# A change to a kernel

A Trainium2 kernel in raw Bass. Each change is traced through the code before it is run; then its result is given, and at the end why.

## The inputs

The reference program's inputs, by name, type and shape:

~~~text
L0_attn_x: float32 [4, 1024, 256]
L0_attn_Wq: float32 [256, 256]
L0_attn_bq: float32 [256]
L0_attn_Wk: float32 [256, 64]
L0_attn_bk: float32 [64]
L0_attn_Wv: float32 [256, 64]
L0_attn_bv: float32 [64]
L0_attn_Wc: float32 [64, 64]
L0_attn_We: float32 [64, 64]
L0_attn_Wo: float32 [256, 256]
L0_attn_bo: float32 [256]
L0_attn_gamma: float32 [256]
L0_attn_beta: float32 [256]
L0_ffn_W_r: float32 [256, 256]
L0_ffn_W_k: float32 [256, 256]
L0_ffn_W_v: float32 [256, 256]
L0_ffn_mu_r: float32 [256]
L0_ffn_mu_k: float32 [256]
~~~

## The kernel

This version passes the check below. Parts that the changes do not touch are left out, as marked.

~~~python
from contextlib import ExitStack
import numpy as np
import concourse.bass as bass
from concourse import mybir
P = 128
ALU = mybir.AluOpType
ACT = mybir.ActivationFunctionType
F32 = mybir.dt.float32
F32R = mybir.dt.float32r
AX_X = mybir.AxisListType.X
LN_EPS = 1e-5
DEN_EPS = 1e-6
def build(nc, x, wq, bq, wk, bk, wv, bv, wc, we, wo, bo, gamma, beta, w_r, w_k, w_v, mu_r, mu_k, out):
    NB, S, D = x.shape
    NC = S // P
    KD = D // P
    G, HD = 4, 16
    KV = G * HD
    HALF = P // 2
    T = NB * P
    XBUF, SLOTS = 3, 6
    assert D == 256 and NB == 4 and KV == wk.shape[1] and NC >= 4
    def chunk_at(dram, n):
        return dram[:, n * P:(n + 1) * P, :].rearrange("b t d -> t b d")
    with ExitStack() as ctx:
        def sb(name, *shape):
            return ctx.enter_context(nc.sbuf_tensor(name, [P, *shape], F32))
        def pair(name, *shape):
            return [sb(f"{name}{i}", *shape) for i in range(2)]
        def sem(name):
            return ctx.enter_context(nc.semaphore(name))
        def bank(name, *shape):
            return ctx.enter_context(nc.psum_tensor(name, [P, *shape], F32))
        def flat(t):
            names = "abcd"[:len(t.shape) - 1]
            return t[:] if len(names) == 1 else t[:].rearrange(f"p {' '.join(names)} -> p ({' '.join(names)})")
        def view(t, start, *shape):
            part = flat(t)[:, start:start + int(np.prod(shape))]
            names = "abcd"[:len(shape)]
            return part.rearrange(f"p ({' '.join(names)}) -> p {' '.join(names)}", **dict(zip(names, shape)))
        ps_z = bank("ps_z", G, 512)
        ps_y = bank("ps_y", 512)
        x0, x1, x2 = bank("ps_x0", 512), bank("ps_x1", 512), bank("ps_x2", 512)
# ... lines 44 to 65 left out
        eq, qf = sb("eq", 2, T), pair("qf", 2, T)
        kb, ek, kf = sb("kb", NB, KV), sb("ek", NB, KV), sb("kf", NB, G, 2, HD)
        v_half, v_pad = sb("v_half", NB, 2, KV), pair("v_pad", NB, 2, G, 2, HD)
        kfT = pair("kfT", 2 * NB, 2, HALF)
        ksum = pair("ksum", NB, P)
        prod = eq
        rden, rden_bc = sb("rden", P), pair("rden_bc", NB, 2, P)
# ... lines 73 to 76 left out
        ka_p, wv_p = ([ctx.enter_context(nc.sbuf_tensor(f"{name}_{part}", [P, *shape], F32R)) for part in ("high", "low")]
                      for name, shape in (("ka", (2, T)), ("wv", (KD, D))))
        s_kd = sem("kf_doubled")
        aT_p, wq_p = ([ctx.enter_context(nc.sbuf_tensor(f"{name}_{part}", [P, *shape], F32R)) for part in ("high", "low")]
                      for name, shape in (("aT", (KD, T)), ("wq", (KD, 2, P))))
        wr_p = [ctx.enter_context(nc.sbuf_tensor(f"wr_{part}", [P, KD, D], F32R)) for part in ("high", "low")]
        xr_p = [ctx.enter_context(nc.sbuf_tensor(f"xr_{part}", [P, KD, T], F32R)) for part in ("high", "low")]
# ... lines 84 to 87 left out
        stats1, mv1, rstd1 = sb("stats1", NB, 6), sb("mv1", NB, 2), sb("rstd1", NB)
        neg_mean1, nbias1 = sb("neg_mean1", NB), sb("nbias1", NB)
        s_nb1, s_n1 = sem("nbias1_ready"), sem("y_scaled")
# ... lines 91 to 95 left out
        wq_in = view(xr, KD * D, KD, D)
        wkvT, bkv_lhs = view(k_act, 0, 2, D), view(k_act, 2 * D, 2, P)
        wk_in, wv_in = view(k_act, 2 * D + 2 * P, KD, KV), view(k_act, 2 * D + 2 * P + KD * KV, KD, KV)
        c_in, bias_in = sem("compression_weights_in"), sem("kv_biases_in")
        kv_in, q_in, ffn_w_in, rows_in = sem("kv_weights_in"), sem("q_weights_in"), sem("ffn_weights_in"), sem("rows_in")
        wq_ready, out_stored, x_loaded = sem("wq_ready"), [sem(f"out_stored{i}") for i in range(2)], [sem(f"x_loaded{i}") for i in range(XBUF)]
        pool_link, pool_const, dve_const, bias_lhs = sem("pool_link"), sem("pool_const"), sem("dve_const"), sem("bias_lhs")
        prep_ps, prep_sb, ffn_w_ps, ffn_w_sb = sem("prep_ps"), sem("prep_sb"), sem("ffn_weights_ps"), sem("ffn_weights_ready")
        s_st0, s_rs0, s_nb0, s_a, s_xb, s_ab = (
            sem("stats0_done"), sem("rstd0_done"), sem("nbias0_ready"), sem("a_ready"), sem("xbeta_ready"), sem("abo_ready"))
        s_aT_ps, s_aT, s_q_ps, s_nq, s_eq, s_qf = (
            sem("aT_ps"), sem("aT_ready"), sem("q_ps"), sem("negq"), sem("expq"), sem("qf_ready"))
        s_kv_ps, s_kv, s_ek, s_nk, s_kf, s_vh, s_vp = (
            sem("kv_ps"), sem("kv_ready"), sem("expk"), sem("negk"), sem("kf_ready"), sem("v_half_ready"), sem("v_heads_ready"))
        s_kT_ps, s_kT, s_ks, s_dS_ps, s_tail, s_state = (
            sem("kT_ps"), sem("kT_ready"), sem("ksum_ready"), sem("dstate_ps"), sem("tail_ready"), sem("state_ready"))
        s_prod, s_den_ps, s_rden, s_rb_ps, s_rb = (
            sem("prod_ready"), sem("den_ps"), sem("rden_ready"), sem("rdenbc_ps"), sem("rdenbc_ready"))
        s_sc, s_pr, s_o, s_oT = sem("scores_ps"), sem("probs_ready"), sem("o_ps"), sem("oT_ready")
        s_y_ps, s_y, s_st1, s_rs1, s_t, s_x2 = (
            sem("y_ps"), sem("y_ready"), sem("stats1_done"), sem("rstd1_done"), sem("t_ready"), sem("x2_ready"))
        s_st2, s_rs2, s_nb2, s_z = sem("stats2_done"), sem("rstd2_done"), sem("nbias2_ready"), sem("z_ready")
        s_zT_ps, s_zcar, s_zT, s_dz, s_xk, s_xr = (
            sem("zT_ps"), sem("zshift_ready"), sem("zT_ready"), sem("dz_ready"), sem("xk_ready"), sem("xr_ready"))
        s_vl, s_gl = sem("last_v_ps"), sem("last_gated")
        s_var = sem("first_variance_ready")
        s_last, s_lastp, s_den = sem("last_out_ready"), sem("last_out_ready_pool"), sem("den_ready")
# ... lines 123 to 125 left out
        LAST = NC - 1
# ... lines 127 to 139 left out
        KV_IN, C_IN, BIAS_IN, Q_IN, FFN_IN, ROWS_IN = (
# ... lines 141 to 145 left out
        def _(sp):
            def load(n):
                if n >= XBUF:
                    sp.wait_ge(s_xb, n - XBUF + 1)
                    sp.wait_ge(s_a, 4 * (n - XBUF) + 4)
                sp.dma_start(x_in[n % XBUF][:], chunk_at(x, n)).then_inc(x_loaded[n % XBUF], 16)
            def store(m):
                for i in range(2):
                    if m < LAST:
                        sp.wait_ge(s_out, 2 * m + i + 1)
                    else:
                        sp.wait_ge(s_last, i + 1)
                        sp.wait_ge(s_lastp, i + 1)
                    if m >= 1:
                        sp.wait_ge(out_stored[i], 16 * m)
                    sp.dma_start(chunk_at(out, m)[:, 2 * i:2 * i + 2, :],
                                 x2_tok[m % 3][:, 2 * i:2 * i + 2, :]).then_inc(out_stored[i], 16)
            load(0)
            with nc.allow_non_contiguous_dma(reason="bias and mixing vectors, one element a partition"):
# ... lines 165 to 180 left out
            for i in range(2):
                sp.wait_ge(out_stored[i], 16 * NC)
        @block.gpsimd
        def _(pool):
            PL = nc.gpsimd
            links = [0]
            def link(ins):
                links[0] += 1
                ins.then_inc(pool_link, 1)
                pool.wait_ge(pool_link, links[0])
            def rstd(dst, mv, done, value):
                PL.tensor_tensor(dst[:], mv[:, :, 1], ln_eps[:], ALU.add).then_inc(done, 1)
                pool.wait_ge(done, value)
                PL.tensor_tensor(dst[:], dst[:], neg_half[:], ALU.pow).then_inc(done, 1)
            def scale_and_bias(n, mv, neg_mean, dst, nbias, stats_done, done, bias_done):
                pool.wait_ge(stats_done, 8 * n + 8)
                PL.tensor_tensor(neg_mean[:], mv[:, :, 0], neg_one[:], ALU.mult).then_inc(bias_done, 1)
                rstd(dst, mv, done, 2 * n + 1)
                pool.wait_ge(done, 2 * n + 2)
                pool.wait_ge(bias_done, 2 * n + 1)
                PL.tensor_tensor(nbias[:], neg_mean[:], dst[:], ALU.mult).then_inc(bias_done, 1)
            def norm_x(n):
                if n >= 1:
                    pool.wait_ge(s_a, 4 * n)
                scale_and_bias(n, mv0, neg_mean0, rstd0, nbias0, s_st0, s_rs0, s_nb0)
            def first_norm(m):
                pool.wait_ge(s_st1, 8 * m + 8)
                if m >= 1:
                    pool.wait_ge(s_x2, 4 * m)
                rstd(rstd1, mv1, s_rs1, 2 * m + 1)
            def scale_residual(m):
                for b in range(NB + 1):
                    if b < NB:
                        pool.wait_ge(s_n1, b + 1)
                        PL.tensor_tensor(y_tok[:, b, :], y_tok[:, b, :], gamma_bc[:], ALU.mult).then_inc(s_t, 1)
                    if b:
                        pool.wait_ge(s_t, b)
                        PL.tensor_tensor(x2_tok[m % 3][:, b - 1, :], y_tok[:, b - 1, :], xb_tok[m % 2][:, b - 1, :],
                                         ALU.add).then_inc(s_x2, 1)
            def second_norm(m):
                if m >= 1:
                    pool.wait_ge(s_z, 4 * m)
                scale_and_bias(m, mv2, neg_mean2, rstd2, nbias2, s_st2, s_rs2, s_nb2)
            def add_bo(n):
                pool.wait_ge(s_a, 4 * n + 4)
                if n >= 2:
                    pool.wait_ge(s_y, 2 * n - 2)
                PL.tensor_tensor(abo_tok[n % 2][:], a_tok[n % 2][:], bo_bc[:].unsqueeze(1).to_broadcast([P, NB, D]),
                                 ALU.add).then_inc(s_ab, 1)
            def add_beta(n):
                if n >= 2:
                    pool.wait_ge(s_x2, 4 * n - 4)
                pool.wait_ge(x_loaded[n % XBUF], x_value(n))
                PL.tensor_tensor(xb_tok[n % 2][:], x_in[n % XBUF][:], beta_bc[:].unsqueeze(1).to_broadcast([P, NB, D]),
                                 ALU.add).then_inc(s_xb, 1)
            def denominator_terms(n):
                pool.wait_ge(s_ks, 4 * n + 4)
                pool.wait_ge(s_qf, 2 * n + 2)
                if n >= 1:
                    pool.wait_ge(s_den_ps, n)
                for a in range(2):
                    PL.tensor_tensor(prod[:, a, :], qf[n % 2][:, a, :], flat(ksum[n % 2]), ALU.mult).then_inc(s_prod, 1)
            def token_difference(m):
                for k in range(KD):
                    pool.wait_ge(s_zT, 2 * m + k + 1)
                    if m >= 1:
                        pool.wait_ge(s_xr, 2 * m - 1 + k)
                    PL.tensor_tensor(dz[:, k], zT[:, k, :, 1:P + 1], zT[:, k, :, 0:P], ALU.subtract).then_inc(s_dz, 1)
            def finish(m):
                for i in range(2):
                    pool.wait_ge(s_gt, 2 * m + i + 1)
                    PL.tensor_tensor(x2_tok[m % 3][:, 2 * i:2 * i + 2, :], tanh_r[:, i].rearrange("p (b d) -> p b d", b=2),
                                     x2_tok[m % 3][:, 2 * i:2 * i + 2, :], ALU.add).then_inc(s_out, 1)
            def step(c):
                n, m, f = c + 1, c - 1, c - 2
                if f >= 0:
                    token_difference(f)
                if n + 1 < NC:
                    norm_x(n + 1)
                if f >= 0:
                    add_bo(n)
                    first_norm(m)
                    add_beta(n)
                    denominator_terms(n)
                    second_norm(m)
                else:
                    if m >= 0:
                        scale_and_bias(m, mv1, neg_mean1, rstd1, nbias1, s_st1, s_rs1, s_nb1)
                        scale_residual(m)
                    else:
                        pool.wait_ge(s_kf, 2 * n + 2)
                    if m < 0:
                        add_bo(n)
                        add_beta(n)
                        pool.wait_ge(wr_split, 1)
                        PL.tensor_tensor(wr_p[1][:], wrT[:], wr_p[0][:].bitcast(F32), ALU.subtract).then_inc(wr_split, 1)
# ... lines 277 to 286 left out
            def finale(c):
# ... lines 288 to 293 left out
                for h in range(2):
                    rows = slice(2 * h, 2 * h + 2)
                    pool.wait_ge(s_st2, 8 * c + 4 * h + 4)
                    if h == 0:
                        pool.wait_ge(s_z, 4 * c)
                    PL.tensor_tensor(neg_mean2[:, rows], mv2[:, rows, 0], neg_one[:, rows], ALU.mult).then_inc(s_nb2, 1)
                    PL.tensor_tensor(rstd2[:, rows], mv2[:, rows, 1], ln_eps[:, rows], ALU.add).then_inc(s_rs2, 1)
                    pool.wait_ge(s_rs2, 2 * c + 2 * h + 1)
                    PL.tensor_tensor(rstd2[:, rows], rstd2[:, rows], neg_half[:, rows], ALU.pow).then_inc(s_rs2, 1)
                    pool.wait_ge(s_rs2, 2 * c + 2 * h + 2)
                    pool.wait_ge(s_nb2, 2 * c + 2 * h + 1)
                    PL.tensor_tensor(nbias2[:, rows], neg_mean2[:, rows], rstd2[:, rows], ALU.mult).then_inc(s_nb2, 1)
                finish(f)
                finish(m)
                for i in range(2):
                    pool.wait_ge(s_gl, 2 * i + 1)
                    PL.tensor_tensor(x2_tok[c % 3][:, 2 * i, :], tanh_r[:, i, 0:D], x2_tok[c % 3][:, 2 * i, :],
                                     ALU.add).then_inc(s_lastp, 1)
            link(PL.memset(ident[:], 0.0))
            link(PL.affine_select(out=ident[:], in_=ident[:], compare_op=ALU.not_equal, fill=1.0, base=0,
# ... lines 314 to 323 left out
            for h in range(2):
                rows = slice(2 * h, 2 * h + 2)
                pool.wait_ge(s_var, h + 1)
                PL.tensor_tensor(rstd0[:, rows], rstd0[:, rows], neg_half[:, rows], ALU.pow).then_inc(s_rs0, 1)
            PL.tensor_tensor(neg_mean0[:], mv0[:, :, 0], neg_one[:], ALU.mult).then_inc(s_nb0, 1)
            pool.wait_ge(s_rs0, 2)
            pool.wait_ge(s_nb0, 1)
            PL.tensor_tensor(nbias0[:], neg_mean0[:], rstd0[:], ALU.mult).then_inc(s_nb0, 1)
            norm_x(1)
            link(PL.memset(causal[:], 1.0))
# ... lines 334 to 350 left out
            pool.wait_ge(rows_in, ROWS_IN)
            pool.wait_ge(s_prod, 1)
            add_bo(0)
            add_beta(0)
# ... lines 355 to 358 left out
        def _(pe):
            mm, tr = nc.tensor.matmul, nc.tensor.transpose
            def transpose_a(n, k, free):
                pe.wait_ge(s_a, 4 * n + 4)
                if free is not None:
                    pe.wait_ge(*free)
                bk_ = (x2, x0)[k]
                for b in range(NB):
                    last = tr(bk_[:, b * P:(b + 1) * P], a_tok[n % 2][:, b, k * P:(k + 1) * P], ident[:])
                last.then_inc(s_aT_ps, 1)
            def keys_values(n):
                pe.wait_ge(s_aT, 2 * n + 2)
                for b in range(NB):
                    for k in range(KD):
                        last = mm(x0[:, b * P:(b + 1) * P], aT[:, k, b * P:(b + 1) * P], wkv_sb[:, k, :],
                                  start=(k == 0), stop=(k == KD - 1))
                last.then_inc(s_kv_ps, 1)
            def queries(n, a, bk_):
                for k in range(KD):
                    last = mm(bk_[:, :], wq_sb[:, k, a, :], aT[:, k, :], start=(k == 0), stop=(k == KD - 1))
                last.then_inc(s_q_ps, 1)
            def query_parts(n, a, bk_):
                pe.wait_ge(s_aTh, 2 * n)
                for k in range(KD):
                    for part in range(2):
                        mm(bk_[:, :], wq_p[part][:, k, a, :], aT_p[0][:, k, :], start=(k == 0 and part == 0), stop=False)
                pe.wait_ge(s_aTl, 2 * n)
                for k in range(KD):
                    last = mm(bk_[:, :], wq_p[0][:, k, a, :], aT_p[1][:, k, :], start=False, stop=(k == KD - 1))
                last.then_inc(s_q_ps, 1)
            def keys_transposed(n):
                pe.wait_ge(s_kf, 2 * n + 2)
                if n >= 1:
                    pe.wait_ge(s_kd, n)
                for b in range(NB):
                    last = tr(x2[:, b * P:(b + 1) * P], kf[:, b, :, :, :], ident[:])
                last.then_inc(s_kT_ps, 1)
            def state_increments(n):
                pe.wait_ge(s_vh, n + 1)
                if n:
                    pe.wait_ge(s_qf, 2 * n + 1)
                for b in range(NB):
                    for g in range(G):
                        last = mm(x0[32 * g:32 * g + 32, 32 * b:32 * b + 32], kf[:, b, g, :, :],
                                  v_half[:, b, :, HD * g:HD * g + HD], start=True, stop=True, skip_group_check=True)
                last.then_inc(s_dS_ps, 1)
            def denominators(n):
                for a in range(2):
                    pe.wait_ge(s_prod, 2 * n + a + 1)
                    for b in range(NB):
                        last = mm(x0[32 * b:32 * b + 32, 0:P], head_cols[:, a, :], prod[:, a, b * P:(b + 1) * P],
                                  start=(a == 0), stop=(a == 1), skip_group_check=True)
                last.then_inc(s_den_ps, 1)
            def spread_reciprocals(n, banks):
                pe.wait_ge(s_rden, n + 1)
                for a in range(2):
                    for b in range(NB):
                        rows = slice(32 * b, 32 * b + 32)
                        last = mm(banks[b][:, a * P:(a + 1) * P], head_rows[rows, a, :], rden[rows, :],
                                  start=True, stop=True, skip_group_check=True)
                last.then_inc(s_rb_ps, 1)
            def scores(c, b):
                if b == 0:
# ... lines 422 to 436 left out
            def outputs(c, b):
                if b == 0:
                    pe.wait_ge(s_vp, 4 * c + 4)
                    pe.wait_ge(s_state, 4 * c + 3)
                if c or b:
# ... lines 442 to 455 left out
            def out_projection(m, i, bk_):
                for b in (2 * i, 2 * i + 1):
                    pe.wait_ge(s_oT, 4 * m + b + 1)
                    for a in range(2):
                        last = mm(bk_[:, (b % 2) * D:(b % 2 + 1) * D], oT[m % 2][:, a, b, :], wo_sb[:, a, :],
                                  start=(a == 0), stop=(a == 1))
                last.then_inc(s_y_ps, 1)
            def transpose_z(m, bk0, bk1):
                for b in range(NB):
                    pe.wait_ge(s_z, 4 * m + b + 1)
                    for k, bk_ in ((0, bk0), (1, bk1)):
                        last = tr(bk_[:, b * P:(b + 1) * P], z_tok[:, b, k * P:(k + 1) * P], ident[:])
                        if b == NB - 1:
                            last.then_inc(s_zT_ps, 1)
            def mix_k(m, n, bk_):
                for k in range(KD):
                    pe.wait_ge(s_xk, 2 * m + k + 1)
                    last = mm(bk_[:, :], wkT[:, k, n * P:(n + 1) * P], xk[:, k, :, :], start=(k == 0), stop=(k == KD - 1))
                last.then_inc(s_k_ps, 1)
            def mix_r(m, i, bk_):
                pe.wait_ge(s_xr, 2 * m + 2)
                for b in (2 * i, 2 * i + 1):
                    for k in range(KD):
                        last = mm(bk_[:, (b % 2) * D:(b % 2 + 1) * D], xr[:, k, b, :], wrT[:, k, :],
                                  start=(k == 0), stop=(k == KD - 1))
                last.then_inc(s_r_ps, 1)
            def mix_r_parts(m, i, bk_):
                pe.wait_ge(s_xrh, xr_value(m))
                for b in (2 * i, 2 * i + 1):
                    out = bk_[:, (b % 2) * D:(b % 2 + 1) * D]
                    for k in range(KD):
                        for part in range(2):
                            mm(out, xr_p[0][:, k, b * P:(b + 1) * P], wr_p[part][:, k, :], start=(k == 0 and part == 0), stop=False)
                    if b == 0:
                        pe.wait_ge(s_xrl, xr_value(m))
                    for k in range(KD):
                        last = mm(out, xr_p[1][:, k, b * P:(b + 1) * P], wr_p[0][:, k, :], start=False, stop=(k == KD - 1))
                last.then_inc(s_r_ps, 1)
            def mix_v(m, i, bk_):
                pe.wait_ge(s_ka, 2 * m + 2)
                for b in (2 * i, 2 * i + 1):
                    for k in range(KD):
                        last = mm(bk_[:, (b % 2) * D:(b % 2 + 1) * D], k_act[:, k, b * P:(b + 1) * P], wvT[:, k, :],
                                  start=(k == 0), stop=(k == KD - 1))
                last.then_inc(s_v_ps, 1)
            def mix_v_parts(m, i, bk_):
                pe.wait_ge(s_kah, ka_value(m))
                for b in (2 * i, 2 * i + 1):
                    out = bk_[:, (b % 2) * D:(b % 2 + 1) * D]
                    for k in range(KD):
                        for part in range(2):
                            mm(out, ka_p[0][:, k, b * P:(b + 1) * P], wv_p[part][:, k, :], start=(k == 0 and part == 0), stop=False)
                    if b == 0:
                        pe.wait_ge(s_kal, ka_value(m))
                    for k in range(KD):
                        last = mm(out, ka_p[1][:, k, b * P:(b + 1) * P], wv_p[0][:, k, :], start=False, stop=(k == KD - 1))
                last.then_inc(s_v_ps, 1)
            def mix_v_by_batch(m, banks):
                pe.wait_ge(s_kah, ka_value(m))
                pe.wait_ge(s_zT, 2 * m + 2)
                for b, bk_ in enumerate(banks):
                    for k in range(KD):
                        for part in range(2):
                            mm(bk_[:, 0:D], ka_p[0][:, k, b * P:(b + 1) * P], wv_p[part][:, k, :], start=(k == 0 and part == 0), stop=False)
                    if b == 0:
                        pe.wait_ge(s_kal, ka_value(m))
                    for k in range(KD):
                        last = mm(bk_[:, 0:D], ka_p[1][:, k, b * P:(b + 1) * P], wv_p[0][:, k, :], start=False, stop=(k == KD - 1))
                    last.then_inc(s_vl, 1)
            def keep_busy(count, bk_=z3):
                for _ in range(count):
                    mm(bk_[:, 0:P], ident[:], ident[:], start=True, stop=True)
            def ffn_weight(i, bk_):
                for k in range(KD):
                    for n in range(KD):
                        last = tr(bk_[:, (k * KD + n) * P:(k * KD + n + 1) * P], ffn_in[i][:, n, k * P:(k + 1) * P], ident[:])
                last.then_inc(ffn_w_ps, 1)
            def step(c):
# ... lines 534 to 537 left out
                if f >= 1:
                    pe.wait_ge(s_den, c + 1)
                    pe.wait_ge(s_gt, 2 * f - 1)
                    transpose_z(f, x0, x1)
# ... lines 542 to 637 left out
            def finale(c):
                m, f = c - 1, c - 2
                pe.wait_ge(s_den, c + 1)
                out_projection(m, 0, x0)
                pe.wait_ge(s_pr, 8 * c + 2)
# ... lines 643 to 730 left out
            keys_transposed(0)
            pe.wait_ge(s_kv, 2)
            state_increments(0)
            keep_busy(10)
# ... lines 735 to 743 left out
        def _(act):
            AC = nc.scalar
            def copy(dst, src, **kw):
                return AC.activation(dst, src, ACT.Copy, **kw)
            def a_out(n, k):
                if n >= 1:
                    act.wait_ge(s_q_ps, 2 * n)
                act.wait_ge(s_aT_ps, 2 * n + k + 1)
                copy(aT[:, k, :], (x2, x0)[k][:, :]).then_inc(s_aT, 1)
            def keys(n):
                act.wait_ge(s_kv, 2 * n + 1)
                if n >= 1:
                    act.wait_ge(s_kf, 2 * n)
                AC.activation(ek[:], kb[:], ACT.Relu, scale=-1.0).then_inc(s_nk, 1)
                act.wait_ge(s_nk, n + 1)
                AC.activation(ek[:], ek[:], ACT.Exp, scale=-1.0).then_inc(s_ek, 1)
                act.wait_ge(s_kv, 2 * n + 2)
                copy(v_half[0:HALF, :, 0, :], v_half[0:HALF, :, 1, :]).then_inc(s_vh, 1)
            def queries(n, a, bk_):
                act.wait_ge(s_q_ps, 2 * n + a + 1)
                if n >= 1:
                    act.wait_ge(s_qf, 2 * n - 1 + a)
                    act.wait_ge(s_den_ps, n)
                AC.activation(eq[:, a, :], bk_[:, :], ACT.Relu, bias=neg_bq[:, a:a + 1], scale=-1.0).then_inc(s_nq, 1)
                act.wait_ge(s_nq, 2 * n + a + 1)
                AC.activation(eq[:, a, :], eq[:, a, :], ACT.Exp, scale=-1.0).then_inc(s_eq, 1)
            def values(n):
                act.wait_ge(s_kv, 2 * n + 2)
                if n >= 2:
                    act.wait_ge(s_o, 4 * n - 4)
                for j in range(2):
                    for u in range(2):
                        copy(v_pad[n % 2][HALF * j:HALF * j + HALF, :, u, :, j, :],
                             v_half[HALF * u:HALF * u + HALF, :, 1, :].rearrange("p b (g d) -> p b g d", d=HD)
                             ).then_inc(s_vp, 1)
            def double_keys(n):
                act.wait_ge(s_kf, 2 * n + 2)
                copy(kf[:, :, :, 1, :], kf[:, :, :, 0, :]).then_inc(s_kd, 1)
            def guarded_denominators(n):
                act.wait_ge(s_den_ps, n + 1)
                act.wait_ge(s_rb_ps, n)
                copy(rden[:], x0[:, 0:P], bias=DEN_EPS).then_inc(s_den, 1)
            def state_blocks(n):
                act.wait_ge(s_tail, n + 1)
                for u in range(2):
                    for j in range(2):
                        copy(state[:, (2 * n + 1 + u) % SLOTS, :, j, :], tail[n % 2][:, :, u, :],
                             scale=row_mask[:, j:j + 1]).then_inc(s_state, 1)
            def keys_transposed(n):
                act.wait_ge(s_ks, 4 * n + 4)
                if n >= 2:
                    act.wait_ge(s_sc, 8 * n - 8)
                for j in range(2):
                    copy(kfT[n % 2][:, :, j, :], x2[:, :].rearrange("p (r s) -> p r s", s=HALF),
                         scale=row_mask[:, j:j + 1]).then_inc(s_kT, 1)
            def reciprocals(n):
                act.wait_ge(s_rb_ps, n + 1)
                if n >= 2:
                    act.wait_ge(s_oT, 4 * n - 4)
                copy(rden_bc[n % 2][:].rearrange("p b a t -> p b (a t)"), ps_z[:, :, 0:2 * P]).then_inc(s_rb, 1)
            def normalise_x(n, rows=range(NB)):
                act.wait_ge(x_loaded[n % XBUF], x_value(n))
                act.wait_ge(s_nb0, 2 * n + 2)
                if n >= 2:
                    act.wait_ge(s_aT_ps, 2 * n - 2)
                    act.wait_ge(s_ab, n - 1)
                for b in rows:
                    AC.activation(a_tok[n % 2][:, b, :], x_in[n % XBUF][:, b, :], ACT.Identity, bias=nbias0[:, b:b + 1],
                                  scale=rstd0[:, b:b + 1]).then_inc(s_a, 1)
            def normalise_y(m):
                act.wait_ge(s_nb1, 2 * m + 2)
                for b in range(NB):
                    AC.activation(y_tok[:, b, :], y_tok[:, b, :], ACT.Identity, bias=nbias1[:, b:b + 1],
                                  scale=rstd1[:, b:b + 1]).then_inc(s_n1, 1)
            def normalise_z(m):
                act.wait_ge(s_nb2, 2 * m + 2)
                if m >= 1:
                    act.wait_ge(s_zT_ps, 2 * m)
                for b in range(NB):
                    if m == LAST and b == 2:
                        act.wait_ge(s_nb2, 2 * m + 4)
                    AC.activation(z_tok[:, b, :], x2_tok[m % 3][:, b, :], ACT.Identity, bias=nbias2[:, b:b + 1],
                                  scale=rstd2[:, b:b + 1]).then_inc(s_z, 1)
            def shift_z(m, bk0, bk1):
                if m >= 1:
                    act.wait_ge(s_xr, 2 * m)
                copy(zT[:, :, :, 0], zT[:, :, :, P]).then_inc(s_zcar, 1)
                act.wait_ge(s_zcar, m + 1)
                for k, bk_ in ((0, bk0), (1, bk1)):
                    act.wait_ge(s_zT_ps, 2 * m + k + 1)
                    copy(zT[:, k, :, 1:P + 1], bk_[:, :].rearrange("p (b t) -> p b t", b=NB)).then_inc(s_zT, 1)
            def channel_k(m, n, bk_, parts=False):
                act.wait_ge(s_k_ps, 2 * m + n + 1)
                if m >= 1:
                    act.wait_ge(s_v_ps, 2 * m)
                AC.activation(k_act[:, n, :], bk_[:, :], ACT.Relu).then_inc(s_rl, 1)
                act.wait_ge(s_rl, 2 * m + n + 1)
                AC.activation(k_act[:, n, :], k_act[:, n, :], ACT.Square).then_inc(s_ka, 1)
                if parts:
                    act.wait_ge(s_ka, 2 * m + n + 1)
                    copy(ka_p[0][:, n, :], k_act[:, n, :]).then_inc(s_kah, 1)
            def high_xr(m):
                if m >= 1:
                    act.wait_ge(s_r_ps, 2 * m)
                for k in range(KD):
                    act.wait_ge(s_xr, 2 * m + k + 1)
                    copy(xr_p[0][:, k, :], xr[:, k].rearrange("p b t -> p (b t)")).then_inc(s_xrh, 1)
            def gate_r(m, i, bk_):
                act.wait_ge(s_r_ps, 2 * m + i + 1)
                if m >= 1:
                    act.wait_ge(s_out, 2 * m - 1 + i)
                AC.activation(tanh_r[:, i, :], bk_[:, :], ACT.Tanh, scale=0.5).then_inc(s_th, 1)
            def step(c):
                n, m, f = c + 1, c - 1, c - 2
# ... lines 858 to 866 left out
                if c == 0:
                    act.wait_ge(ffn_w_ps, 1)
                    copy(flat(wrT), x1[:, :]).then_inc(ffn_w_sb, 1)
                if c in (0, 2):
                    reciprocals(c)
                if f >= 0:
                    high_xr(f)
                for k in range(KD):
                    act.wait_ge(s_aT, 2 * n + k + 1)
                    copy(aT_p[0][:, k, :], aT[:, k, :]).then_inc(s_aTh, 1)
                if c == 1:
                    reciprocals(c)
# ... lines 879 to 882 left out
                if c >= 1:
                    keys(n)
                if f >= 0:
                    gate_r(f, 0, x1)
                if c == 1:
                    normalise_y(m)
                double_keys(n)
                if c == 0:
                    act.wait_ge(ffn_w_sb, 1)
                    copy(flat(wr_p[0]), flat(wrT)).then_inc(wr_split, 1)
                if f >= 0:
                    gate_r(f, 1, x2)
                queries(n, 0, x0)
                queries(n, 1, x1)
                values(n)
                if c == 0:
                    act.wait_ge(ffn_w_ps, 2)
                    copy(flat(wkT), x1[:, :]).then_inc(ffn_w_sb, 1)
                    keys_transposed(n)
                state_blocks(n)
                if f >= 0:
                    channel_k(f, 0, x1, True)
                    channel_k(f, 1, x0, True)
                if f >= 0:
                    guarded_denominators(n)
                if c >= 1:
                    keys_transposed(n)
                if c == 0:
                    act.wait_ge(ffn_w_ps, 3)
                    copy(flat(wvT), x1[:, :], scale=0.5).then_inc(ffn_w_sb, 1)
                    act.wait_ge(ffn_w_sb, 3)
                    copy(flat(wv_p[0]), flat(wvT)).then_inc(wv_split, 1)
                if m >= 1:
                    normalise_z(m)
            def finale(c):
                m, f = c - 1, c - 2
                reciprocals(c)
# ... lines 920 to 943 left out
            copy(wcT[0:64, :], z0[0:64, 0:64])
            copy(wkvT[0:64, :, :].rearrange("p i n -> p (i n)"), z1[0:64, :]).then_inc(prep_sb, 1)
            act.wait_ge(prep_ps, 2)
            copy(cewe[0:64, :], z0[0:64, 128:128 + KV]).then_inc(prep_sb, 1)
            act.wait_ge(q_in, Q_IN)
            for k in range(KD):
# ... lines 950 to 955 left out
            copy(flat(wkv_sb), ps_y[:, 0:256])
            copy(bkv_bc[:], ps_y[:, 256:384]).then_inc(prep_sb, 1)
            act.wait_ge(wq_ready, 1)
            copy(flat(wq_p[0]), flat(wq_sb)).then_inc(wq_split, 1)
            normalise_x(1, (0, 1))
            act.wait_ge(dve_const, 2)
# ... lines 962 to 967 left out
            for j in range(2):
                copy(kfT[0][:, :, j, :], x2[:, :].rearrange("p (r s) -> p r s", s=HALF),
                     scale=row_mask[:, j:j + 1]).then_inc(s_kT, 1)
            values(0)
            state_blocks(0)
# ... lines 973 to 977 left out
        def _(dve):
            V = nc.vector
            def row_stats(src, stats, done, value, rows):
                for b in rows:
                    V.bn_stats(stats[:, b, :], src[:, b, :]).then_inc(done, 1)
            def row_means(stats, mv, done, value, rows=range(NB)):
                dve.wait_ge(done, value + len(rows))
                V.memset(wait_carrier[:], 0.0)
                for b in rows:
                    V.bn_aggr(mv[:, b, :], stats[:, b, :]).then_inc(done, 1)
            def norm_x(n):
                dve.wait_ge(x_loaded[n % XBUF], x_value(n))
                if n >= 1:
                    dve.wait_ge(s_nb0, 2 * n)
                row_stats(x_in[n % XBUF], stats0, s_st0, 8 * n, range(NB))
                row_means(stats0, mv0, s_st0, 8 * n)
            def keys_values(n, parts=(0, 1)):
                dve.wait_ge(s_kv_ps, n + 1)
                if n >= 1:
                    dve.wait_ge(s_vp, 4 * n)
                    dve.wait_ge(s_dS_ps, n)
                kv = x0[:, :].rearrange("p (b n) -> p b n", b=NB)
                bias = bkv_bc[:].unsqueeze(1).to_broadcast([P, NB, 2 * KV])
                if 0 in parts:
                    V.tensor_tensor(kb[:], kv[:, :, 0:KV], bias[:, :, 0:KV], ALU.add).then_inc(s_kv, 1)
                if 1 in parts:
                    V.tensor_tensor(v_half[:, :, 1, :], kv[:, :, KV:2 * KV], bias[:, :, KV:2 * KV], ALU.add).then_inc(s_kv, 1)
            def key_features(n):
                dve.wait_ge(s_ek, n + 1)
                for j in range(1 if n else 2):
                    V.scalar_tensor_tensor(out=kf[:, :, :, j, :], in0=kb[:].rearrange("p b (g d) -> p b g d", d=HD),
                                           scalar=1.0, in1=ek[:].rearrange("p b (g d) -> p b g d", d=HD),
                                           op0=ALU.add, op1=ALU.max).then_inc(s_kf, 2 if n else 1)
            def queries(n, a, bk_):
                dve.wait_ge(s_eq, 2 * n + a + 1)
                V.scalar_tensor_tensor(out=qf[n % 2][:, a, :], in0=bk_[:, :], scalar=bq_1[:, a:a + 1],
                                       in1=eq[:, a, :], op0=ALU.add, op1=ALU.max).then_inc(s_qf, 1)
            def key_sums(n):
                dve.wait_ge(s_kT_ps, n + 1)
                if n >= 2:
                    dve.wait_ge(s_prod, 2 * n - 2)
                for b in range(NB):
                    before = ksum[(n - 1) % 2][:, b, P - 1:P] if n else 0.0
                    V.tensor_tensor_scan(ksum[n % 2][:, b, :], ones[:], x2[:, b * P:(b + 1) * P], before,
                                         ALU.mult, ALU.add).then_inc(s_ks, 1)
            def states(n):
                dve.wait_ge(s_dS_ps, n + 1)
                V.tensor_tensor(tail[n % 2][:], x0[:, 0:NB * 2 * HD].rearrange("p (b u d) -> p b u d", b=NB, u=2),
                                tail[(n - 1) % 2][:, :, 1:2, :].to_broadcast([P, NB, 2, HD]), ALU.add).then_inc(s_tail, 1)
            def reciprocal(n):
                if n < 3:
                    dve.wait_ge(s_den_ps, n + 1)
                    if n >= 1:
                        dve.wait_ge(s_rb_ps, n)
                    V.tensor_scalar(rden[:], x0[:, 0:P], DEN_EPS, None, ALU.add).then_inc(s_den, 1)
                dve.wait_ge(s_den, n + 1)
                V.reciprocal(rden[:], rden[:]).then_inc(s_rden, 1)
            def prepare_denominators():
                dve.wait_ge(s_ks, 4)
                dve.wait_ge(s_qf, 2)
                V.tensor_tensor(prod[:], qf[0][:], flat(ksum[0]).unsqueeze(1).to_broadcast([P, 2, T]),
                                ALU.mult).then_inc(s_prod, 2)
            def mask(c, b):
                if c or b >= 2:
                    dve.wait_ge(s_o, 4 * c + b - 1)
                dve.wait_ge(s_sc, 8 * c + 2 * b + 2)
                V.tensor_tensor(probs[b % 2][:].rearrange("p g (r s) -> p g r s", s=HALF),
                                ps_z[:, :, 0:2 * P].rearrange("p g (r s) -> p g r s", s=HALF),
                                causal[:].unsqueeze(1).unsqueeze(1).to_broadcast([P, G, 4, HALF]),
                                ALU.mult).then_inc(s_pr, 2)
            def divide(c, b):
                dve.wait_ge(s_o, 4 * c + b + 1)
                if b == 0:
                    dve.wait_ge(s_rb, c + 1)
                    if c >= 2:
                        dve.wait_ge(s_y_ps, 2 * c - 2)
                off = (b % 2) * 2 * P
                V.tensor_tensor(oT[c % 2][:, :, b, :].rearrange("p a (u s) -> p a u s", u=2),
                                ps_y[:, off:off + 2 * P].rearrange("p (u a s) -> p a u s", u=2, a=2),
                                rden_bc[c % 2][:, b, :, :].rearrange("p a (u s) -> p a u s", u=2), ALU.mult).then_inc(s_oT, 1)
            def add_residual(m, i, bk_):
                if i == 0:
                    dve.wait_ge(s_ab, m + 1)
                    if m >= 1:
                        dve.wait_ge(s_x2, 4 * m)
                        dve.wait_ge(s_rs1, 2 * m)
                dve.wait_ge(s_y_ps, 2 * m + i + 1)
                V.tensor_tensor(y_tok[:, 2 * i:2 * i + 2, :], bk_[:, :].rearrange("p (b d) -> p b d", b=2),
                                abo_tok[m % 2][:, 2 * i:2 * i + 2, :], ALU.add).then_inc(s_y, 1)
                dve.wait_ge(s_y, 2 * m + i + 1)
                row_stats(y_tok, stats1, s_st1, 8 * m, (2 * i, 2 * i + 1))
                if i == 1:
                    row_means(stats1, mv1, s_st1, 8 * m)
            def centre(m):
                dve.wait_ge(s_st1, 8 * m + 8)
                for b in range(NB):
                    V.scalar_tensor_tensor(out=y_tok[:, b, :], in0=y_tok[:, b, :], scalar=mv1[:, b, 0:1], in1=gamma_bc[:],
                                           op0=ALU.subtract, op1=ALU.mult).then_inc(s_t, 1)
            def second_residual(m, rows=range(NB)):
                dve.wait_ge(s_rs1, 2 * m + 2)
                dve.wait_ge(s_xb, m + 1)
                if m >= 3:
                    dve.wait_ge(out_stored[0], 16 * (m - 2))
                    dve.wait_ge(out_stored[1], 16 * (m - 2))
                for b in rows:
                    dve.wait_ge(s_t, 4 * m + b + 1)
                    V.scalar_tensor_tensor(out=x2_tok[m % 3][:, b, :], in0=y_tok[:, b, :], scalar=rstd1[:, b:b + 1],
                                           in1=xb_tok[m % 2][:, b, :], op0=ALU.mult, op1=ALU.add).then_inc(s_x2, 1)
            def second_stats(m, rows=range(NB)):
                if m >= 1:
                    dve.wait_ge(s_nb2, 2 * m)
                dve.wait_ge(s_x2, 4 * m + rows[-1] + 1)
                row_stats(x2_tok[m % 3], stats2, s_st2, 8 * m, rows)
                if rows[-1] == NB - 1:
                    row_means(stats2, mv2, s_st2, 8 * m)
            def token_shift(m, k, dst, mu, done, read):
                if m >= 1:
                    dve.wait_ge(read, 2 * m)
                dve.wait_ge(s_dz, 2 * m + k + 1)
                V.scalar_tensor_tensor(out=dst[:, k], in0=dz[:, k], scalar=mu[:, k:k + 1],
                                       in1=zT[:, k, :, 0:P], op0=ALU.mult, op1=ALU.add).then_inc(done, 1)
            def token_difference(m, k):
                dve.wait_ge(s_zT, 2 * m + k + 1)
                V.tensor_tensor(dz[:, k], zT[:, k, :, 1:P + 1], zT[:, k, :, 0:P], ALU.subtract).then_inc(s_dz, 1)
            for_k, for_r = (xk, mu_k_col, s_xk, s_k_ps), (xr, mu_r_col, s_xr, s_r_ps)
            def gate(m, i, bk_):
                dve.wait_ge(s_th, 2 * m + i + 1)
                dve.wait_ge(s_v_ps, 2 * m + i + 1)
                V.scalar_tensor_tensor(out=tanh_r[:, i, :], in0=tanh_r[:, i, :], scalar=1.0, in1=bk_[:, :],
                                       op0=ALU.add, op1=ALU.mult).then_inc(s_gt, 1)
            def step(c):
                n, m, f = c + 1, c - 1, c - 2
# ... lines 1110 to 1116 left out
                    short_step(c, n, m)
                    return
                if f == 0:
                    add_residual(m, 0, x1)
                token_shift(f, 0, *for_r)
                token_shift(f, 1, *for_r)
                if f >= 1:
                    add_residual(m, 0, x1)
                low_xr(f)
                add_residual(m, 1, x2 if f else x1)
                mask(c, 1)
                keys_values(n)
                centre(m)
                key_features(n)
                low_a(n)
                second_residual(m)
                divide(c, 0)
                mask(c, 2)
                queries(n, 0, x0)
                token_shift(f, 0, *for_k)
                queries(n, 1, x1)
                token_shift(f, 1, *for_k)
                divide(c, 1)
                states(n)
                key_sums(n)
                second_stats(m)
                mask(c, 3)
                divide(c, 2)
                low_part(f, 0)
                low_part(f, 1)
                reciprocal(n)
                divide(c, 3)
                gate(f, 0, x1)
                gate(f, 1, x2)
            def low_a(n):
                for k in range(KD):
                    dve.wait_ge(s_aTh, 2 * n - 1 + k)
                    V.tensor_tensor(aT_p[1][:, k, :], aT[:, k, :], aT_p[0][:, k, :].bitcast(F32), ALU.subtract).then_inc(s_aTl, 1)
            def low_xr(m):
                if m >= 1:
                    dve.wait_ge(s_r_ps, 2 * m)
                for k in range(KD):
                    dve.wait_ge(s_xrh, xr_value(m) - 1 + k)
                    V.tensor_tensor(xr_p[1][:, k, :], xr[:, k].rearrange("p b t -> p (b t)"), xr_p[0][:, k, :].bitcast(F32),
                                    ALU.subtract).then_inc(s_xrl, 1)
            def low_part(m, n):
                dve.wait_ge(s_kah, ka_value(m) - 1 + n)
                if m >= 1:
                    dve.wait_ge(s_v_ps, 2 * m)
                V.tensor_tensor(ka_p[1][:, n, :], k_act[:, n, :], ka_p[0][:, n, :].bitcast(F32), ALU.subtract).then_inc(s_kal, 1)
# ... lines 1167 to 1195 left out
            def finale(c):
# ... lines 1197 to 1243 left out
                for b in range(NB):
# ... lines 1245 to 1247 left out
                    V.scalar_tensor_tensor(out=tanh_r[:, i, cols], in0=tanh_r[:, i, cols], scalar=1.0,
                                           in1=(x1, ps_y, x0, x2)[b][:, 0:D], op0=ALU.add, op1=ALU.mult).then_inc(s_gl, 1)
                    if b % 2:
                        dve.wait_ge(s_gl, b + 1)
                        V.tensor_tensor(x2_tok[c % 3][:, b, :], tanh_r[:, i, cols], x2_tok[c % 3][:, b, :], ALU.add).then_inc(s_last, 1)
            for t in (*v_pad, v_half, tail[1]):
                V.memset(t[:], 0.0)
# ... lines 1255 to 1257 left out
            for h in range(2):
# ... lines 1259 to 1264 left out
                dve.wait_ge(s_st0, 4 * h + 4)
                V.tensor_scalar(rstd0[:, rows], mv0[:, rows, 1], LN_EPS, None, ALU.add).then_inc(s_var, 1)
            dve.wait_ge(pool_const, 1)
            for j in range(2):
# ... lines 1269 to 1274 left out
            def norm_x_scale(n):
                dve.wait_ge(s_st0, 8 * n + 8)
                for b in range(NB):
                    dve.wait_ge(s_rs0, 2 * n + (2 if n else b // 2 + 1))
                    V.tensor_scalar(a_tok[n % 2][:, b, :], x_in[n][:, b, :], mv0[:, b, 0:1], rstd0[:, b:b + 1], ALU.subtract,
                                    ALU.mult).then_inc(s_a, 1)
            norm_x_scale(0)
            norm_x(1)
# ... lines 1283 to 1298 left out
_INS = ['L0_attn_x', 'L0_attn_Wq', 'L0_attn_bq', 'L0_attn_Wk', 'L0_attn_bk', 'L0_attn_Wv', 'L0_attn_bv', 'L0_attn_Wc',
        'L0_attn_We', 'L0_attn_Wo', 'L0_attn_bo', 'L0_attn_gamma', 'L0_attn_beta', 'L0_ffn_W_r', 'L0_ffn_W_k',
        'L0_ffn_W_v', 'L0_ffn_mu_r', 'L0_ffn_mu_k']
def kernel(**inputs):
# ... lines 1303 to 1308 left out
    for name in _INS:
        a = _np.ascontiguousarray(inputs[name])
        arrays[f"in_{name}_dram"] = a
        args.append(nc.dram_tensor(f"in_{name}_dram", a.shape, _mybir.dt.from_np(a.dtype), kind="ExternalInput").ap())
    args.append(nc.dram_tensor("out_dram", inputs['L0_attn_x'].shape, _mybir.dt.float32, kind="ExternalOutput").ap())
# ... lines 1314 to 1317 left out
~~~

## The check

Each version is built for the chip and then run in the instruction-level simulator with its race detector on. The run must end, and the outputs must be finite and agree with the reference within bounds. A version can fail by a data race, a semaphore race, a deadlock, NaN or inf, wrong values, a read of memory that it has not written, or a refusal by the build. The simulator fills memory that was never written with NaN and refuses most reads of bytes that still belong to an earlier tile.

## Change 1, to the kernel above

~~~diff
--- before.py
+++ after.py
@@ -105,8 +105,8 @@
             sem("stats0_done"), sem("rstd0_done"), sem("nbias0_ready"), sem("a_ready"), sem("xbeta_ready"), sem("abo_ready"))
         s_aT_ps, s_aT, s_q_ps, s_nq, s_eq, s_qf = (
             sem("aT_ps"), sem("aT_ready"), sem("q_ps"), sem("negq"), sem("expq"), sem("qf_ready"))
-        s_kv_ps, s_kv, s_ek, s_nk, s_kf, s_vh, s_vp = (
-            sem("kv_ps"), sem("kv_ready"), sem("expk"), sem("negk"), sem("kf_ready"), sem("v_half_ready"), sem("v_heads_ready"))
+        s_kv_ps, s_kv, s_ek, s_ekm, s_kf, s_vh, s_vp = (
+            sem("kv_ps"), sem("kv_ready"), sem("expk"), sem("expk_min"), sem("kf_ready"), sem("v_half_ready"), sem("v_heads_ready"))
         s_kT_ps, s_kT, s_ks, s_dS_ps, s_tail, s_state = (
             sem("kT_ps"), sem("kT_ready"), sem("ksum_ready"), sem("dstate_ps"), sem("tail_ready"), sem("state_ready"))
         s_prod, s_den_ps, s_rden, s_rb_ps, s_rb = (
@@ -209,12 +209,16 @@
                     pool.wait_ge(s_x2, 4 * m)
                 rstd(rstd1, mv1, s_rs1, 2 * m + 1)
             def scale_residual(m):
+                if m >= 3:
+                    for i in range(2):
+                        pool.wait_ge(out_stored[i], 16 * (m - 2))
+                    pool.wait_ge(s_z, 4 * m - 8)
                 for b in range(NB + 1):
                     if b < NB:
-                        pool.wait_ge(s_n1, b + 1)
+                        pool.wait_ge(s_n1, 4 * m + b + 1)
                         PL.tensor_tensor(y_tok[:, b, :], y_tok[:, b, :], gamma_bc[:], ALU.mult).then_inc(s_t, 1)
                     if b:
-                        pool.wait_ge(s_t, b)
+                        pool.wait_ge(s_t, 4 * m + b)
                         PL.tensor_tensor(x2_tok[m % 3][:, b - 1, :], y_tok[:, b - 1, :], xb_tok[m % 2][:, b - 1, :],
                                          ALU.add).then_inc(s_x2, 1)
             def second_norm(m):
@@ -238,8 +242,8 @@
                 pool.wait_ge(s_qf, 2 * n + 2)
                 if n >= 1:
                     pool.wait_ge(s_den_ps, n)
-                for a in range(2):
-                    PL.tensor_tensor(prod[:, a, :], qf[n % 2][:, a, :], flat(ksum[n % 2]), ALU.mult).then_inc(s_prod, 1)
+                PL.tensor_tensor(prod[:], qf[n % 2][:], flat(ksum[n % 2]).unsqueeze(1).to_broadcast([P, 2, T]),
+                                 ALU.mult).then_inc(s_prod, 1)
             def token_difference(m):
                 for k in range(KD):
                     pool.wait_ge(s_zT, 2 * m + k + 1)
@@ -259,7 +263,8 @@
                     norm_x(n + 1)
                 if f >= 0:
                     add_bo(n)
-                    first_norm(m)
+                    scale_and_bias(m, mv1, neg_mean1, rstd1, nbias1, s_st1, s_rs1, s_nb1)
+                    scale_residual(m)
                     add_beta(n)
                     denominator_terms(n)
                     second_norm(m)
@@ -403,8 +408,8 @@
                                   v_half[:, b, :, HD * g:HD * g + HD], start=True, stop=True, skip_group_check=True)
                 last.then_inc(s_dS_ps, 1)
             def denominators(n):
+                pe.wait_ge(s_prod, n + 1)
                 for a in range(2):
-                    pe.wait_ge(s_prod, 2 * n + a + 1)
                     for b in range(NB):
                         last = mm(x0[32 * b:32 * b + 32, 0:P], head_cols[:, a, :], prod[:, a, b * P:(b + 1) * P],
                                   start=(a == 0), stop=(a == 1), skip_group_check=True)
@@ -754,9 +759,7 @@
                 act.wait_ge(s_kv, 2 * n + 1)
                 if n >= 1:
                     act.wait_ge(s_kf, 2 * n)
-                AC.activation(ek[:], kb[:], ACT.Relu, scale=-1.0).then_inc(s_nk, 1)
-                act.wait_ge(s_nk, n + 1)
-                AC.activation(ek[:], ek[:], ACT.Exp, scale=-1.0).then_inc(s_ek, 1)
+                AC.activation(ek[:], kb[:], ACT.Exp).then_inc(s_ek, 1)
                 act.wait_ge(s_kv, 2 * n + 2)
                 copy(v_half[0:HALF, :, 0, :], v_half[0:HALF, :, 1, :]).then_inc(s_vh, 1)
             def queries(n, a, bk_):
@@ -779,10 +782,6 @@
             def double_keys(n):
                 act.wait_ge(s_kf, 2 * n + 2)
                 copy(kf[:, :, :, 1, :], kf[:, :, :, 0, :]).then_inc(s_kd, 1)
-            def guarded_denominators(n):
-                act.wait_ge(s_den_ps, n + 1)
-                act.wait_ge(s_rb_ps, n)
-                copy(rden[:], x0[:, 0:P], bias=DEN_EPS).then_inc(s_den, 1)
             def state_blocks(n):
                 act.wait_ge(s_tail, n + 1)
                 for u in range(2):
@@ -892,6 +891,7 @@
                     copy(flat(wr_p[0]), flat(wrT)).then_inc(wr_split, 1)
                 if f >= 0:
                     gate_r(f, 1, x2)
+                    normalise_y(m)
                 queries(n, 0, x0)
                 queries(n, 1, x1)
                 values(n)
@@ -903,8 +903,6 @@
                 if f >= 0:
                     channel_k(f, 0, x1, True)
                     channel_k(f, 1, x0, True)
-                if f >= 0:
-                    guarded_denominators(n)
                 if c >= 1:
                     keys_transposed(n)
                 if c == 0:
@@ -1004,6 +1002,8 @@
                     V.tensor_tensor(v_half[:, :, 1, :], kv[:, :, KV:2 * KV], bias[:, :, KV:2 * KV], ALU.add).then_inc(s_kv, 1)
             def key_features(n):
                 dve.wait_ge(s_ek, n + 1)
+                V.tensor_scalar(ek[:], ek[:], 1.0, None, ALU.min).then_inc(s_ekm, 1)
+                dve.wait_ge(s_ekm, n + 1)
                 for j in range(1 if n else 2):
                     V.scalar_tensor_tensor(out=kf[:, :, :, j, :], in0=kb[:].rearrange("p b (g d) -> p b g d", d=HD),
                                            scalar=1.0, in1=ek[:].rearrange("p b (g d) -> p b g d", d=HD),
@@ -1015,7 +1015,7 @@
             def key_sums(n):
                 dve.wait_ge(s_kT_ps, n + 1)
                 if n >= 2:
-                    dve.wait_ge(s_prod, 2 * n - 2)
+                    dve.wait_ge(s_prod, n - 1)
                 for b in range(NB):
                     before = ksum[(n - 1) % 2][:, b, P - 1:P] if n else 0.0
                     V.tensor_tensor_scan(ksum[n % 2][:, b, :], ones[:], x2[:, b * P:(b + 1) * P], before,
@@ -1025,18 +1025,17 @@
                 V.tensor_tensor(tail[n % 2][:], x0[:, 0:NB * 2 * HD].rearrange("p (b u d) -> p b u d", b=NB, u=2),
                                 tail[(n - 1) % 2][:, :, 1:2, :].to_broadcast([P, NB, 2, HD]), ALU.add).then_inc(s_tail, 1)
             def reciprocal(n):
-                if n < 3:
-                    dve.wait_ge(s_den_ps, n + 1)
-                    if n >= 1:
-                        dve.wait_ge(s_rb_ps, n)
-                    V.tensor_scalar(rden[:], x0[:, 0:P], DEN_EPS, None, ALU.add).then_inc(s_den, 1)
+                dve.wait_ge(s_den_ps, n + 1)
+                if n >= 1:
+                    dve.wait_ge(s_rb_ps, n)
+                V.tensor_scalar(rden[:], x0[:, 0:P], DEN_EPS, None, ALU.add).then_inc(s_den, 1)
                 dve.wait_ge(s_den, n + 1)
                 V.reciprocal(rden[:], rden[:]).then_inc(s_rden, 1)
             def prepare_denominators():
                 dve.wait_ge(s_ks, 4)
                 dve.wait_ge(s_qf, 2)
                 V.tensor_tensor(prod[:], qf[0][:], flat(ksum[0]).unsqueeze(1).to_broadcast([P, 2, T]),
-                                ALU.mult).then_inc(s_prod, 2)
+                                ALU.mult).then_inc(s_prod, 1)
             def mask(c, b):
                 if c or b >= 2:
                     dve.wait_ge(s_o, 4 * c + b - 1)
@@ -1126,16 +1125,14 @@
                 add_residual(m, 1, x2 if f else x1)
                 mask(c, 1)
                 keys_values(n)
-                centre(m)
                 key_features(n)
                 low_a(n)
-                second_residual(m)
                 divide(c, 0)
                 mask(c, 2)
                 queries(n, 0, x0)
                 token_shift(f, 0, *for_k)
+                token_shift(f, 1, *for_k)
                 queries(n, 1, x1)
-                token_shift(f, 1, *for_k)
                 divide(c, 1)
                 states(n)
                 key_sums(n)
~~~

### Trace

1. Hunks in order.
- Semaphores: `s_nk` is replaced by `s_ekm`.
- Pool `scale_residual`: for m >= 3 adds waits on `out_stored[i]` and `s_z`; the waits on `s_n1` and `s_t` gain `4 * m`. Touches `y_tok`, `x2_tok[m % 3]`, `xb_tok[m % 2]`.
- Pool `denominator_terms`: one multiply over all of `prod` (alias of `eq`), `s_prod` +1 per chunk.
- Pool `step`, f >= 0: `first_norm(m)` becomes `scale_and_bias(m, mv1, ...)` plus `scale_residual(m)`; touches `neg_mean1`, `rstd1`, `nbias1`, `s_st1`, `s_rs1`, `s_nb1`.
- PE `denominators`: one wait `s_prod >= n + 1`.
- ACT `keys`: a single `Exp` of `kb` into `ek`.
- ACT `guarded_denominators` is removed, with its call.
- ACT `step`: `normalise_y(m)` added after `gate_r(f, 1, x2)` for f >= 0.
- DVE `key_features`: in-place min on `ek`, `s_ekm`.
- DVE `key_sums`: `s_prod >= n - 1`.
- DVE `reciprocal`: the add of `DEN_EPS` from `x0` into `rden` for every n.
- DVE `prepare_denominators`: `s_prod` +1.
- DVE `step`: `centre(m)` and `second_residual(m)` removed; `token_shift(f, 1, *for_k)` moved ahead of `queries(n, 1, x1)`.

2. `s_prod` counts. `prepare_denominators` gives 1, chunk n then gives n + 1. PE waits n + 1: 1, 2, 3. `key_sums(2)` waits 1, the read of `ksum[0]` by chunk 0; `key_sums(5)` waits 4, chunk 3, same parity. The prologue `pool.wait_ge(s_prod, 1)` is met at 1. The counts agree in the printed lines; left-out lines are not assessed.

3. `ek`. exp(-relu(-k)) equals min(exp(k), 1); an overflow needs k above about 88, which is improbable for projections of normalised rows. ACT overwrites `ek` after `s_kf >= 2 * n`, which follows the min and the feature op of chunk n - 1. The min follows `s_ek >= n + 1`, and its reader follows `s_ekm >= n + 1`. That chain is complete.

4. `rden`. The DVE add waits `s_den_ps >= n + 1` and `s_rb_ps >= n`, the two waits of the removed ACT block. It reads PSUM on DVE, a legal operand. `s_den` still rises by one per chunk, so `pe.wait_ge(s_den, c + 1)` keeps its meaning.

5. Counts on the new normalisation path. Step c = 1 runs m = 0: `s_nb1` reaches 2, `s_n1` 4, `s_t` 4, `s_x2` 4. Step c = 2 runs m = 1: Pool waits `s_st1 >= 16`, `s_nb1` goes 3, 4; ACT `normalise_y(1)` waits 4 and takes `s_n1` to 8; Pool waits 5..8, `s_t` 5..8, `s_x2` reaches 8. The finale is left out; whether it still calls `centre` and `second_residual` cannot be read. If it does, `s_t`, `s_x2` and `s_rs1` stay in step, since both paths add 4, 4 and 2 per chunk.

6. Is there a cycle through `normalise_y(m)`? In ACT step c it stands behind `gate_r(f, 1, x2)`. It needs `s_nb1`, from Pool, which needs `s_st1` from DVE `add_residual(m, 1, ...)`, early in the DVE step. Ahead of it on Pool: `token_difference(f)`, `norm_x(n + 1)`, `add_bo(n)`, all ahead of `first_norm` before the change, whose `s_rs1` the old `second_residual` awaited before `queries`. ACT `queries` now come behind `normalise_y`, so that dependence existed already on DVE.
`gate_r(f, i)` waits `s_out >= 2 * f - 1 + i`: for f = 1 values 1, 2, from `finish(0)`. Its call is left out; it needs `gate(0, ..)` at the end of DVE step 2, so it belongs to the end of Pool step 2 or thereabouts, before this point. Pool `scale_residual(m)` waits `out_stored >= 16 * (m - 2)`: m = 3 at c = 4 needs `store(0)`, which needs `s_out >= 2`, long met. At c = 5, m = 4 needs `store(1)` after `finish(1)`, f of step 3. `s_z >= 4 * m - 8` is `normalise_z(m - 3)`. DVE `second_stats(m)` waits `s_x2 >= 4 * m + 4`, produced by Pool before `denominator_terms(n)`. No printed cycle closes.

7. `y_tok`. DVE writes it, `bn_stats` reads it and increments `s_st1`; Pool waits `8 * m + 8`, ACT waits `s_nb1`, Pool waits `s_n1` then `s_t`. DVE overwrites for m + 1 after `s_x2 >= 4 * (m + 1)`. Ordered throughout.

8. `nbias1`, `rstd1`, `neg_mean1`, `mv1`. `first_norm` carried `s_x2 >= 4 * m`, now dropped. Pool itself waited `s_n1 >= 4 * (m - 1) + 4` in `scale_residual(m - 1)`, so ACT's reads of `rstd1` and `nbias1` are done. `neg_mean1` was read by the `nbias` op, whose increment ACT awaited before `s_n1`. `mv1` is overwritten by `bn_aggr` of m + 1 after `s_x2 >= 4m + 4` and `s_rs1 >= 2m + 2`; the `neg_mean1` read precedes `s_nb1`, `s_n1`, `s_x2`. These close.

9. `xb_tok[m % 2]`. The removed `second_residual(m)` held `dve.wait_ge(s_xb, m + 1)`. The new reader is the Pool add in `scale_residual(m)`, with no wait on `s_xb`. The writer is Pool `add_beta(m)`, run in step c = m - 1 with `then_inc(s_xb, 1)`; the read is in step m + 1. Queue order alone is no completion order; the Trainium skill, GPSIMD Engine Reference, states that completion gates only waiters on the semaphore and does not hold back the next Pool instruction. Is there a transitive order? The only other printed waiter is SP `load(n)`: `s_xb >= n - 2`. `load(m + 3)` follows `add_beta(m)`; its `x_loaded` is awaited by DVE `norm_x(m + 3)`, then Pool `norm_x(m + 3)` via `s_st0`. Pool step c runs `norm_x(c + 2)`, which at c = m + 1 is `norm_x(m + 3)`, ahead of `scale_residual(m)`. The chain closes while m + 3 < NC. For m = 0 (c = 1) the same line gives `norm_x(3)`.

10. Last trips. Step c has n = c + 1 <= NC - 1, so the last step is c = NC - 2, m = NC - 3. There n + 1 = NC, `norm_x` is skipped and `load(NC)` does not exist. No `s_xb` chain covers `add_beta(NC - 3)`, issued in step NC - 4. What remains: later Pool instructions incremented semaphores that Pool awaited, for example `rstd`'s `pool.wait_ge(done, value)` in `second_norm`. Does waiting on a later Pool instruction imply the earlier one finished? Each core takes its 16 partitions of each instruction in turn, per that page, and completion needs all eight cores with writes drained; the read uses the same partitions on the same core as the write. With two steps of awaited Pool instructions between, the access is ordered on that account, though no direct semaphore edge exists.

11. `xb_tok` overwrite: `add_beta(n)` waits `s_x2 >= 4n - 4 = 4m + 4`, Pool's own adds. `x2_tok[m % 3]` overwrite: the store of m - 3 is awaited, and it followed `finish(m - 3)`; `second_stats(m - 3)` precedes `s_z`. The moved `token_shift(f, 1, *for_k)` carries its own waits on `s_k_ps` and `s_dz`.

12. Weighing. No certain fault appears in the printed lines. The riskiest access is the `xb_tok` read at m = NC - 3, which lost its `s_xb` wait and rests on awaited later Pool instructions such as `pool.wait_ge(done, value)`; for earlier m, `pool.wait_ge(stats_done, 8 * n + 8)` in `norm_x(n + 1)` closes it. A race report there is possible, a cycle through left-out PE lines less so. The forecast is a pass, by a narrow margin.

Verdict before the run: it passes the check (chance of passing: 50 in 100).

### Result

The version passed the check. It also gave the right result on a Trainium2 chip.

## Why change 1 passed

A near version deadlocked:

~~~text
DeadlockException: Deadlock detected!
simulate(): machine quiescent with 49 timeline(s) still parked — deadlock:
  core 0 I-1429: parked on SemWait { wait: SyncWait { sync_type: semaphore, id: 157, ant_name: Some("prod_ready"), wait_mode: sem_ge_imm, wait_value: Some(4), wait_reg: None }, receive_overhead_ns: 29 }
  core 0 I-305: parked on SemWait { wait: SyncWait { sync_type: semaphore, id: 171, ant_name: Some("x2_ready"), wait_mode: sem_ge_imm, wait_value: Some(8), wait_reg: None }, receive_overhead_ns: 8 }
[cut]
~~~

From that version to this one:

~~~diff
--- before.py
+++ after.py
@@ -265,6 +265,6 @@
                     add_bo(n)
                     scale_and_bias(m, mv1, neg_mean1, rstd1, nbias1, s_st1, s_rs1, s_nb1)
+                    scale_residual(m)
                     add_beta(n)
-                    scale_residual(m)
                     denominator_terms(n)
                     second_norm(m)
~~~

The fragile place is the order inside Pool's `step` for f >= 0. Pool's waits block its own queue, so a wait placed ahead of the instruction that meets it never ends. `add_beta(n)` opens with `pool.wait_ge(s_x2, 4 * n - 4)`. With n = c + 1 and m = c - 1, that value is 4m + 4, the four adds of chunk m. In the passing kernel above DVE's `second_residual(m)` supplied them. The change moves them to Pool's `scale_residual(m)`, so that call must stand before `add_beta(n)`, and here it does.

The near version swapped the two calls. At c = 2 (n = 3, m = 1), `s_x2` stands at 4 after `scale_residual(0)` and `add_beta(3)` waits for 8. The message shows I-305 parked on `x2_ready` at 8, the value of that wait. The message does not name the engine, and DVE's `second_stats(1)` also waits for 8; both waits lack the same four adds of `scale_residual(1)`. I-1429 waits on `prod_ready` at 4, which matches PE `denominators(3)`, starved of `denominator_terms(3)` further down the Pool queue.

The same order protects data: `add_beta(3)` overwrites `xb_tok[1]`, which `scale_residual(1)` reads. The rule comes from the code and the message. The near version on a chip: not run, but the cycle does not depend on timing.

The trace in hindsight. Step 11 decided it: `add_beta(n)` waits 4n - 4 = 4m + 4, "Pool's own adds", though it never stated that this holds only because `scale_residual(m)` comes first; step 6 omitted this wait from its cycle search. Step 5 left the finale open, and step 6 guessed where `finish(0)` is called. Step 10 rested on awaited later Pool instructions, and step 3 on keys staying below about 88. The result settles that the detector reported no race on the `xb_tok` read at m = NC - 3 and that no cycle runs through left-out lines. The chip run was right, which does not prove that read ordered on every schedule.

To carry over. When a semaphore's producer moves onto an engine that also waits on that semaphore, evaluate each such wait for the first steady trip. Check that the incrementing instructions stand earlier in that engine's queue than the wait.
